# A change to a kernel

A Trainium2 kernel in Tile for eight cores. Each change is traced through the code before it is run; then its result is given, and at the end why.

## The inputs

From the reference program:

~~~python
kernel_name = 'mk_prb_d1_jaxref_r4_564115'
~~~

The reference program's inputs, by name, type and shape, before any split over the cores:

~~~text
L0_attn_x: bfloat16 [8, 1024, 256]
L0_attn_Wq: bfloat16 [256, 256]
L0_attn_bq: bfloat16 [256]
L0_attn_Wk: bfloat16 [256, 256]
L0_attn_bk: bfloat16 [256]
L0_attn_Wv: bfloat16 [256, 256]
L0_attn_bv: bfloat16 [256]
L0_attn_Wo: bfloat16 [256, 256]
L0_attn_bo: bfloat16 [256]
L0_attn_g1: bfloat16 [256]
L0_attn_b1: bfloat16 [256]
L0_attn_W1: bfloat16 [256, 1024]
L0_attn_c1: bfloat16 [1024]
L0_attn_W2: bfloat16 [1024, 256]
L0_attn_c2: bfloat16 [256]
L0_attn_g2: bfloat16 [256]
L0_attn_b2: bfloat16 [256]
L0_ffn_gate_w: bfloat16 [8, 256]
L0_ffn_expert_w: bfloat16 [8, 256, 256]
~~~

## The kernel

This version passes the check below. Parts that the changes do not touch are left out, as marked.

~~~python
import ml_dtypes
import numpy as np
from concourse import bass, mybir
from concourse.libnrt import (
    PhysicalAddress,
    get_dma_mask_from_physical,
    logical_to_physical_core_id,
)
BF = mybir.dt.bfloat16
F32 = mybir.dt.float32
I32 = mybir.dt.int32
U32 = mybir.dt.uint32
ALU = mybir.AluOpType
ACTF = mybir.ActivationFunctionType
AX = mybir.AxisListType
S, D, H, HD, FFN, E, NT = 1024, 256, 16, 16, 1024, 8, 8
WIN = 160
PAD = 64
EPS = 1e-5
RANGE = 60
PRO = (64, 0)
def input_shard_spec():
    return {"L0_attn_x": (("core_a", "core_b", "hbm"), None, None)}
def _tables(nc):
    p = np.arange(128)[:, None]
    c = np.arange(32)[None, :]
    first = np.zeros((128, 128), np.float32)
    first[0] = 1.0
    tab = np.concatenate(
        [
            np.eye(128),
            c >= p % 32,
            c <= p % 32,
            first,
            np.broadcast_to(E - np.arange(E), (128, E)),
            (p % 64) // 16 == np.arange(4)[None, :],
            p < np.arange(128)[None, :],
            np.ones((128, 128)),
            np.broadcast_to(128 * np.arange(8), (128, 8)),
            np.broadcast_to(128 * np.tril(np.ones((8, 8)), -1).reshape(-1), (128, 64)),
            np.broadcast_to(np.arange(16), (128, 16)),
        ],
        axis=1,
    )
    return nc.inline_tensor(tab.astype(ml_dtypes.bfloat16), name="tab")
def _band(nc):
    d = np.arange(640)[None, :] - 256 - np.arange(128)[:, None]
    return nc.inline_tensor(np.where(np.abs(d) <= 64, 0.0, -1e30).astype(np.float32), name="band")
def kernel(tc, ins, outs):
    nc = tc.nc
    out = outs[0]
    x = ins["L0_attn_x"]
    V, A, P, PE, SP = nc.vector, nc.scalar, nc.gpsimd, nc.tensor, nc.sync
    from contextlib import ExitStack
    es = ExitStack()
    with es:
        cp = es.enter_context(tc.sbuf_pool(name="const", bufs=1))
        wk = es.enter_context(tc.sbuf_pool(name="work", bufs=3))
        ps_s = es.enter_context(tc.psum_pool(name="ps_s", bufs=2))
        ps_m = es.enter_context(tc.psum_pool(name="ps_m", bufs=2))
        ps_av = es.enter_context(tc.psum_pool(name="ps_av", bufs=2))
        es.enter_context(tc.manual_schedule(engines={mybir.EngineType.Pool, mybir.EngineType.SP}))
        def ct(shape, dt, name):
            return cp.tile(shape, dt, name=name)
        def zero(eng, ap):
            eng.memset(ap.bitcast(F32), 0.0)
# ... lines 67 to 69 left out
        A.dma_start(out=tab[:], in_=_tables(nc)[:, :])
        for c in range(4):
            SP.dma_start(out=xt[:, 2 * c : 2 * c + 2, :], in_=xv[:, 2 * c : 2 * c + 2, :])
        def load_w(name, kt, n, eng):
            t = ct([128, kt, n], BF, name)
            eng.dma_start(out=t[:], in_=ins[name][:, :].rearrange("(k p) n -> p k n", p=128))
            return t
        ident = tab[:, 0:128]
        tri = tab[:, 128:192].rearrange("p (a c) -> p a c", a=2)
        firstrow = tab[:, 192:320]
# ... lines 80 to 86 left out
        Wq = load_w("L0_attn_Wq", 2, D, A)
        Wv = load_w("L0_attn_Wv", 2, D, SP)
        def load_pp(name, k):
            t = ct([128, k], BF, name + "_b")
            SP.dma_start(out=t[:], in_=ins[name][:].rearrange("(k p) -> p k", p=128))
            return t
        def load_bc(name):
            t = ct([128, D], BF, name + "_r")
            SP.dma_start(out=t[:], in_=ins[name][:].partition_broadcast(128))
            return t
        def load_row(name):
            t = ct([1, D], BF, name + "_r")
            SP.dma_start(out=t[:], in_=ins[name][:].unsqueeze(0))
            return t
        bqb = load_pp("L0_attn_bq", 2)
        Wo = load_w("L0_attn_Wo", 2, D, SP)
        bvb = load_pp("L0_attn_bv", 2)
        bo = load_row("L0_attn_bo")
        gw = ct([E, D], BF, "gw")
        SP.dma_start(out=gw[:], in_=ins["L0_ffn_gate_w"][:, :])
        ew = ct([128, E, 2, D], BF, "ew")
        ewv = ins["L0_ffn_expert_w"][:, :, :].rearrange("e (f p) h -> p e f h", p=128)
        for c in range(2):
            SP.dma_start(out=ew[:, 4 * c : 4 * c + 4], in_=ewv[:, 4 * c : 4 * c + 4])
        W1 = load_w("L0_attn_W1", 2, FFN, SP)
        b1b = load_pp("L0_attn_b1", 2)
        g1b = load_pp("L0_attn_g1", 2)
# ... lines 114 to 117 left out
        g2 = load_bc("L0_attn_g2")
        W2 = load_w("L0_attn_W2", 8, D, SP)
        kx = ct([128, 2, 2, 16, 4, 32], BF, "kx")
        vs = ct([128, 4, NT, 4, 17], BF, "vs")
        vbdf = [ct([128, 4352], BF, f"vbd{hf}") for hf in range(2)]
        vbd = [v[:].rearrange("p (i s t g d) -> p i s t g d", i=4, s=4, t=4, g=4) for v in vbdf]
        qT = ct([128, 2, S + 2 * PAD], BF, "qT")
        nhalf = ct([128, 8], F32, "nhalf")
        epst = ct([128, 1], F32, "epst")
# ... lines 127 to 132 left out
        es_at = ExitStack()
        atp = es_at.enter_context(tc.sbuf_pool(name="attn", bufs=1))
        NPT = 4
        PT = [atp.tile([128, 2, 4, 576], BF, name=f"PT{i}") for i in range(NPT)]
# ... lines 137 to 158 left out
        NJ = 15
        xs = nc.dram_tensor("xs", [NJ * 128, D], BF)
        ys = nc.dram_tensor("ys", [NJ * 128, D], BF)
        SP.dma_start(out=xs[:, :].rearrange("(j p) d -> p j d", p=128),
                     in_=wz[:, 0:D].unsqueeze(1).to_broadcast([128, NJ, D]))
        wps = ps_av.tile([128, 512], F32, name="av")
        for n in range(26):
            PE.matmul(wps[:], lhsT=wz[:, 0:128], rhs=wz[:], start=True, stop=True)
        mv0 = [wk.tile([128, 2, 2], F32, name=f"mv0{c}") for c in range(4)]
        sds = {}
        def ln0_stats(c):
            for j in range(2):
                st = wk.tile([128, 6], F32, name="st0")
                V.bn_stats(out=st[:], in_=xt[:, 2 * c + j, :])
                V.bn_aggr(out=mv0[c][:, j, :], in_=st[:])
            sds[c] = wk.tile([128, 2], F32, name="sd")
            A.activation(sds[c][:], mv0[c][:, :, 1], ACTF.Sqrt, bias=epst[:])
            if c == 3:
                A.activation(dummy[:, 2:4], sds[c][:], ACTF.Exp, scale=-1.0)
        def ln0_apply(c):
            V.reciprocal(out=mv0[c][:, :, 1], in_=sds[c][:])
            tp = ps_m.tile([128, 2, 256], BF, name="mm")
# ... lines 181 to 192 left out
        def proj(hf):
            cs = slice(512 * hf, 512 * hf + 512)
            for pt in range(2):
                pk = ps_s.tile([128, 2, 512], F32, name="s")
# ... lines 197 to 200 left out
                kT = wk.tile([128, 16, 32], BF, name="kT")
# ... lines 202 to 206 left out
        def vproj(t):
            pv = ps_av.tile([128, 4, 4, 16], F32, name="av")
            for k in range(2):
                PE.matmul(pv[:], lhsT=xnT[:, k, 128 * t : 128 * t + 128],
                          rhs=Wv[:, k, :].rearrange("p (g i d) -> p i g d", g=4, i=4),
                          start=k == 0, stop=k == 1)
            if t % 2:
                A.copy(vs[:, :, t, :, 0:16], pv[:])
            else:
                V.tensor_copy(vs[:, :, t, :, 0:16], pv[:])
        vdram = [nc.dram_tensor(f"vdram{hf}", [128, 1088], BF) for hf in range(2)]
        def vspread(hf):
            ts = slice(4 * hf, 4 * hf + 4)
            SP.dma_start(out=vdram[hf].rearrange("p (i t n) -> p i t n", i=4, t=4),
                         in_=vs[:, :, ts].rearrange("p i t g d -> p i t (g d)"))
            for i in range(4):
                SP.dma_start(
                    out=vbd[hf][32 * i : 32 * i + 32, i].rearrange("j s t g d -> j s (t g d)"),
                    in_=vdram[hf].rearrange("(s j) (i n) -> j i s n", s=4, i=4)[:, i])
# ... lines 226 to 230 left out
        xsb = ct([128, NJ, D], BF, "xsb")
        def gate_scores():
            gp = ps_m.tile([128, 2, E], BF, name="mm")
# ... lines 234 to 236 left out
            sc = ps_m.tile([128, NT, E], F32, name="mm")
# ... lines 238 to 241 left out
            scs = wk.tile([128, NT, E], F32, name="scs")
            V.tensor_copy(scs[:], sc[:])
            mx = wk.tile([128, NT], F32, name="mx")
            V.tensor_reduce(out=mx[:], in_=scs[:], axis=AX.X, op=ALU.max)
            eq = wk.tile([128, NT, E], F32, name="eq")
# ... lines 247 to 249 left out
            code = wk.tile([128, NT], F32, name="code")
            V.tensor_reduce(out=code[:], in_=eq[:], axis=AX.X, op=ALU.max)
            V.tensor_tensor(out=oh[:, 0:NT, :], in0=code[:].unsqueeze(2).to_broadcast([128, NT, E]), in1=eb, op=ALU.is_equal)
        def gate_sort():
            rk = ps_m.tile([128, NT + 1, E], F32, name="mm")
# ... lines 255 to 258 left out
            rks = wk.tile([128, NT + 1, E], F32, name="rks")
            V.tensor_copy(rks[:], rk[:])
            w = wk.tile([128, 16, E], F32, name="gw0")
            tl = wk.tile([128, E], F32, name="tl")
# ... lines 263 to 265 left out
            bs = wk.tile([128, E], F32, name="bs")
            V.tensor_tensor(out=w[:, 0:E, :], in0=below, in1=tl[:].unsqueeze(1).to_broadcast([128, E, E]), op=ALU.mult)
            V.tensor_reduce(out=bs[:], in_=w[:, 0:E, :], axis=AX.X, op=ALU.add)
            po = wk.tile([128, NT, E], F32, name="po")
            V.tensor_tensor(out=po[:], in0=rks[:, 0:NT, :], in1=bs[:].unsqueeze(1).to_broadcast([128, NT, E]), op=ALU.add)
            V.tensor_tensor(out=po[:], in0=po[:], in1=oh[:, 0:NT, :], op=ALU.mult)
            pos = wk.tile([128, NT], F32, name="pos")
# ... lines 273 to 282 left out
            en = wk.tile([1, E], F32, name="en")
# ... lines 284 to 287 left out
            te = wk.tile([1, 16], F32, name="te")
# ... lines 289 to 291 left out
        def load_sorted():
            for h in range(2):
                js = slice(8 * h, min(8 * h + 8, NJ))
                SP.dma_start(out=xsb[:, js, :], in_=xs[:, :].rearrange("(j p) d -> p j d", p=128)[:, js])
        weT = ct([128, E, 2, D], BF, "weT")
        xnb = ct([128, NT, D], BF, "xnb")
        base = ct([128, NT, D], BF, "base")
        c1f = ct([128, 8], F32, "c1f")
        W1g = ct([128, 2, FFN], BF, "W1g")
        dg1 = ct([128, 2, 128], BF, "dg1")
        def fold_wo():
            ro = wk.tile([128, D], BF, name="ro")
            rp = ps_m.tile([128, D], F32, name="mm")
            for k in range(2):
                PE.matmul(rp[:], lhsT=bvb[:, k : k + 1].to_broadcast([128, 128]), rhs=Wo[:, k, :],
                          start=k == 0, stop=False)
            PE.matmul(rp[:], lhsT=firstrow[0:1, :], rhs=bo[:], start=False, stop=True)
            A.copy(ro[:], rp[:])
            V.tensor_tensor(out=xnb[:], in0=xn[:], in1=ro[:].unsqueeze(1).to_broadcast([128, NT, D]), op=ALU.add)
        def fold_w1():
            c1p = ps_m.tile([128, 8], F32, name="mm")
            for f in range(8):
                for k in range(2):
                    PE.matmul(c1p[:, f : f + 1], lhsT=W1[:, k, 128 * f : 128 * f + 128], rhs=b1b[:, k : k + 1],
                              start=k == 0, stop=k == 1)
            V.tensor_tensor(out=c1f[:], in0=c1p[:], in1=c1[:], op=ALU.add)
            for k in range(2):
                V.tensor_scalar_mul(W1g[:, k, :], W1[:, k, :], g1[:, k : k + 1])
                V.tensor_scalar_mul(dg1[:, k, :], ident, g1[:, k : k + 1])
        def we_transpose(e):
            tp = ps_m.tile([128, 2, D], BF, name="mm")
            for k in range(2):
                for f in range(2):
                    PE.transpose(tp[:, k, 128 * f : 128 * f + 128], ew[:, e, f, 128 * k : 128 * k + 128], ident)
            if e % 2:
                A.copy(weT[:, e], tp[:])
            else:
                V.tensor_copy(weT[:, e], tp[:])
        def base_all():
            V.tensor_tensor(out=base[:], in0=xn[:], in1=xt[:], op=ALU.add)
            V.tensor_tensor(out=base[:], in0=base[:], in1=b2[:].unsqueeze(1).to_broadcast([128, NT, D]), op=ALU.add)
        n1T = ct([128, 2, S], BF, "n1T")
        rec = ct([128, NT, H], F32, "rec")
        obs, ots, us, mvs = {}, {}, {}, {}
        def pwin(tb, pr):
            return PT[tb % NPT][:, pr].rearrange("p g (k c) -> p g k c", c=288)[:, :, :, PRO[pr] : PRO[pr] + WIN]
        def scores(tb, pr, pt):
            v = pwin(tb, pr)
            sp = ps_s.tile([128, 2, 512], F32, name="s")
            for kk in range(2):
                kb = 4 * tb + 2 * pr + kk
                w0 = 32 * kb
                for rr in range(2):
                    PE.matmul(
                        sp[:, rr, WIN * kk : WIN * kk + WIN],
                        lhsT=kx[64 * rr : 64 * rr + 64, kb // 16, pt, kb % 16].rearrange("p i j -> p (i j)"),
                        rhs=qT[64 * rr : 64 * rr + 64, pt, w0 : w0 + WIN],
                        start=True, stop=True,
                    )
            A.activation(v[:, 2 * pt : 2 * pt + 2],
                         sp[:, :, 0 : 2 * WIN].rearrange("p r (k c) -> p r k c", c=WIN),
                         ACTF.Exp, scale=0.25)
        def mask(tb, pr):
            v = pwin(tb, pr)
            for a in range(2):
                V.tensor_tensor(
                    out=v[:, :, :, 128 * a : 128 * a + 32], in0=v[:, :, :, 128 * a : 128 * a + 32],
                    in1=tri[:, a, :].unsqueeze(1).unsqueeze(1).to_broadcast([128, 4, 2, 32]), op=ALU.mult)
        def attend(t, g, av):
            kbs = list(range(max(0, 4 * t - 2), min(31, 4 * t + 5) + 1))
            for n, kb in enumerate(kbs):
                tb, kk = kb // 4, kb % 4
                half = t - (tb - 1 if kk < 2 else tb)
                c0 = 256 * (kk % 2) + 128 * half
                PE.matmul(av[:, g], lhsT=PT[tb % NPT][:, kk // 2, g, c0 : c0 + 128],
                          rhs=vbd[kb // 16][:, :, kb % 4, kb // 4 % 4, g, :], start=n == 0, stop=n == len(kbs) - 1)
        def norm(t, av):
            avv = av[:].rearrange("p g i d -> p (g i) d")
            V.reciprocal(out=rec[:, t, :].unsqueeze(2), in_=avv[:, :, 16:17])
            obs[t] = wk.tile([128, H, HD], BF, name="ob")
            V.tensor_tensor(out=obs[t][:], in0=avv[:, :, 0:16],
                            in1=rec[:, t, :].unsqueeze(2).to_broadcast([128, H, HD]), op=ALU.mult)
        def o_transpose(t):
            tp = ps_m.tile([128, 2, 128], BF, name="mm")
            ob = obs[t][:].rearrange("p h d -> p (h d)")
            for k in range(2):
                PE.transpose(tp[:, k, :], ob[:, 128 * k : 128 * k + 128], ident)
            ots[t] = wk.tile([128, 2, 128], BF, name="OT")
            A.copy(ots[t][:], tp[:])
        def o_proj(t):
            pa = ps_m.tile([128, D], F32, name="mm")
            for k in range(2):
                PE.matmul(pa[:], lhsT=ots[t][:, k, :], rhs=Wo[:, k, :], start=k == 0, stop=k == 1)
            us[t] = wk.tile([128, D], F32, name="u")
            V.tensor_tensor(out=us[t][:], in0=pa[:], in1=xnb[:, t, :], op=ALU.add)
            st = wk.tile([128, 6], F32, name="st1")
            mvs[t] = wk.tile([128, 2], F32, name="mv1")
            V.bn_stats(out=st[:], in_=us[t][:])
            V.bn_aggr(out=mvs[t][:], in_=st[:])
            V.tensor_scalar_add(mvs[t][:, 1:2], mvs[t][:, 1:2], EPS)
            P.tensor_tensor(out=mvs[t][:, 1:2], in0=mvs[t][:, 1:2], in1=nhalf[:, 0:1], op=ALU.pow)
        n1s = {}
        def ln1(t):
            n1s[t] = wk.tile([128, D], BF, name="n1")
            V.tensor_scalar(out=n1s[t][:], in0=us[t][:], scalar1=mvs[t][:, 0:1], scalar2=mvs[t][:, 1:2],
                            op0=ALU.subtract, op1=ALU.mult)
        def n1_transpose(t):
            th = ps_m.tile([128, 2, 128], BF, name="mm")
            for k in range(2):
                PE.transpose(th[:, k, :], n1s[t][:, 128 * k : 128 * k + 128], ident)
            A.copy(n1T[:, :, 128 * t : 128 * t + 128], th[:])
        moe = ct([128, NT, D], BF, "moe")
        ysb = ct([128, NJ, D], BF, "ysb")
        xsTs = {}
        regs = []
        def load_experts():
            _, vals = nc.values_load_multi_w_load_instructions(
                tei[0:1, 0:NJ], engines=[mybir.EngineType.PE], min_val=0, max_val=E - 1,
                skip_runtime_bounds_check_because="clamped to E - 1 above, and a sum of 0/1 flags is not negative")
            regs.extend(vals)
        def job_transpose(j):
            tp = ps_m.tile([128, 2, 128], BF, name="mm")
            for k in range(2):
                PE.transpose(tp[:, k, :], xsb[:, j, 128 * k : 128 * k + 128], ident)
            xsTs[j] = wk.tile([128, 2, 128], BF, name="xsT")
            A.copy(xsTs[j][:], tp[:])
        def job_matmul(j):
            pm = ps_m.tile([128, D], F32, name="mm")
            for k in range(2):
                PE.matmul(pm[:], lhsT=xsTs[j][:, k, :], rhs=weT[:, bass.ds(regs[j], 1), k, :],
                          start=k == 0, stop=k == 1)
            V.tensor_copy(ysb[:, j, :], pm[:])
        def expert_out():
            SP.dma_start(out=ys[:, :].rearrange("(j p) d -> p j d", p=128), in_=ysb[:])
        def expert_gather(t):
            P.indirect_dma_start(
                out=moe[:, t, :], out_offset=None,
                in_=ys[:, :], in_offset=bass.IndirectOffsetOnAxis(ap=posi[:, t : t + 1], axis=0))
        ln0_stats(0)
        ln0_stats(1)
# ... lines 432 to 448 left out
        for tb in range(2):
            for pr in range(2):
                for pt in range(2):
                    scores(tb, pr, pt)
                mask(tb, pr)
                if tb == 1 and pr == 0:
                    fold_wo()
        jobs = list(range(NJ))
        pend = []
        def job_step():
            if jobs:
                j = jobs.pop(0)
                job_transpose(j)
                pend.append(j)
            if len(pend) > 1 or (pend and not jobs):
                job_matmul(pend.pop(0))
        okc = ct([128, NT], F32, "okc")
        flag = ct([1, 1], I32, "flag")
        def guard_tile(t):
            lo = wk.tile([128, H], F32, name="lo")
            V.tensor_single_scalar(lo[:], rec[:, t, :], 2.0**-RANGE, op=ALU.is_ge)
            V.scalar_tensor_tensor(out=lo[:], in0=rec[:, t, :], scalar=2.0**RANGE, in1=lo[:],
                                   op0=ALU.is_le, op1=ALU.mult)
            V.tensor_reduce(out=okc[:, t : t + 1], in_=lo[:], axis=AX.X, op=ALU.add)
        def guard_flag():
            okb = wk.tile([128, NT], BF, name="okb")
            V.tensor_copy(okb[:], okc[:])
            cnt = ps_m.tile([1, NT], F32, name="mm")
            PE.matmul(cnt[:], lhsT=ones[:, 0:1], rhs=okb[:], start=True, stop=True)
            cs = wk.tile([1, 1], F32, name="cs")
            V.tensor_reduce(out=cs[:], in_=cnt[:], axis=AX.X, op=ALU.add)
            V.tensor_copy(flag[:], cs[:])
        GT = ct([128, 4, 8, 256], BF, "GT")
        def ffn1(c):
            for f2 in range(4):
                pf = ps_s.tile([128, 2, 512], F32, name="s")
                for w in range(2):
                    f = 2 * f2 + w
                    for k in range(2):
                        PE.matmul(pf[:, w, 0:256], lhsT=W1g[:, k, 128 * f : 128 * f + 128],
                                  rhs=n1T[:, k, 256 * c : 256 * c + 256], start=k == 0, stop=k == 1)
                for w in range(2):
                    f = 2 * f2 + w
                    A.activation(GT[:, c, f, :], pf[:, w, 0:256], ACTF.Gelu_apprx_tanh, bias=c1f[:, f : f + 1])
        def safe_attention(chunks):
            with tc.sbuf_pool(name="safe", bufs=1) as sf:
                bias = sf.tile([128, 640], F32, name="bias")
                A.dma_start(out=bias[:], in_=_band(nc)[:, :])
                qc = sf.tile([128, 128], BF, name="qc")
                kc = sf.tile([128, 3, 4, 32], BF, name="kc")
                vc = sf.tile([128, 3, 2, 17], BF, name="vc")
                bc = sf.tile([128, 384], F32, name="bc")
                sc = sf.tile([128, 2, 384], F32, name="sc")
                mx = sf.tile([128, 2], F32, name="smx")
                pb = sf.tile([128, 2, 384], BF, name="pb")
                pT = sf.tile([128, 2, 384], BF, name="pT")
                rc = sf.tile([128, 2], F32, name="rc")
                ob = sf.tile([128, 4, 4, HD], BF, name="sob")
                oT = sf.tile([128, 2, 128], BF, name="soT")
                u = sf.tile([128, D], F32, name="su")
                st = sf.tile([128, 6], F32, name="sst")
                mv = sf.tile([128, 2], F32, name="smv")
                n1 = sf.tile([128, D], BF, name="sn1")
                def bound(v, hi):
                    return v.with_bounds(min_val=0, max_val=hi)
                with tc.For_i(0, NT, 1) as t:
                    T0 = bound(t - ((t + 7) >> 3) - ((t + 1) >> 3), NT - 3)
                    V.tensor_copy(bc[:], bias[:, bass.ds(bound((T0 - t) * 128 + 256, 256), 384)])
                    with tc.For_i(0, 8, 1) as n:
                        pt, i = bound(n >> 2, 1), bound(n % 4, 3)
                        V.tensor_copy(qc[:], qT[:, bass.ds(pt, 1), bass.ds(t * 128 + PAD, 128)]
                                      .rearrange("p o q -> p (o q)"))
                        for c in range(3):
                            Tc = T0 + c
                            V.tensor_copy(kc[:, c], kx[:, bass.ds(bound(Tc >> 2, 1), 1), bass.ds(pt, 1),
                                                       bass.ds(bound((Tc % 4) * 4, 12), 4), bass.ds(i, 1), :]
                                          .rearrange("p a b k i j -> p (a b k) (i j)"))
                        V.tensor_copy(vc[:], vs[:, bass.ds(i, 1), bass.ds(T0, 3), bass.ds(bound(pt * 2, 2), 2), :]
                                      .rearrange("p o t g d -> p (o t) g d"))
                        sp = ps_s.tile([128, 2, 512], F32, name="s")
                        for rr in range(2):
                            rows = slice(64 * rr, 64 * rr + 64)
                            PE.matmul(sp[:, rr, 0:384], lhsT=qc[rows], rhs=kc[rows], start=True, stop=True)
                        V.scalar_tensor_tensor(out=sc[:], in0=sp[:, :, 0:384], scalar=0.25,
                                               in1=bc[:].unsqueeze(1).to_broadcast([128, 2, 384]),
                                               op0=ALU.mult, op1=ALU.add)
                        V.tensor_reduce(out=mx[:], in_=sc[:], axis=AX.X, op=ALU.max)
                        V.tensor_tensor(out=sc[:], in0=sc[:],
                                        in1=mx[:].unsqueeze(2).to_broadcast([128, 2, 384]), op=ALU.subtract)
                        A.activation(pb[:], sc[:], ACTF.Exp)
                        tp = ps_m.tile([128, 2, 384], BF, name="mm")
                        for rr in range(2):
                            for c in range(3):
                                cs = slice(128 * c, 128 * c + 128)
                                PE.transpose(tp[:, rr, cs], pb[:, rr, cs], ident)
                        V.tensor_copy(pT[:], tp[:])
                        av = ps_av.tile([128, 2, 17], F32, name="av")
                        for rr in range(2):
                            for c in range(3):
                                PE.matmul(av[:, rr], lhsT=pT[:, rr, 128 * c : 128 * c + 128],
                                          rhs=vc[:, c, rr, :], start=c == 0, stop=c == 2)
                        V.reciprocal(out=rc[:].unsqueeze(2), in_=av[:, :, 16:17])
                        V.tensor_tensor(out=ob[:, bass.ds(bound(pt * 2, 2), 2), bass.ds(i, 1), :]
                                        .rearrange("p g o d -> p g (o d)"), in0=av[:, :, 0:16],
                                        in1=rc[:].unsqueeze(2).to_broadcast([128, 2, HD]), op=ALU.mult)
                    tp = ps_m.tile([128, 2, 128], BF, name="mm")
                    obf = ob[:].rearrange("p g i d -> p (g i d)")
                    for k in range(2):
                        PE.transpose(tp[:, k, :], obf[:, 128 * k : 128 * k + 128], ident)
                    V.tensor_copy(oT[:], tp[:])
                    pa = ps_m.tile([128, D], F32, name="mm")
                    for k in range(2):
                        PE.matmul(pa[:], lhsT=oT[:, k, :], rhs=Wo[:, k, :], start=k == 0, stop=k == 1)
                    V.tensor_tensor(out=u[:], in0=pa[:], in1=xnb[:, bass.ds(t, 1), :].rearrange("p o d -> p (o d)"), op=ALU.add)
                    V.bn_stats(out=st[:], in_=u[:])
                    V.bn_aggr(out=mv[:], in_=st[:])
                    V.tensor_scalar_add(mv[:, 1:2], mv[:, 1:2], EPS)
                    P.tensor_tensor(out=mv[:, 1:2], in0=mv[:, 1:2], in1=nhalf[:, 0:1], op=ALU.pow)
                    V.tensor_scalar(out=n1[:], in0=u[:], scalar1=mv[:, 0:1], scalar2=mv[:, 1:2],
                                    op0=ALU.subtract, op1=ALU.mult)
                    th = ps_m.tile([128, 2, 128], BF, name="mm")
                    for k in range(2):
                        PE.transpose(th[:, k, :], n1[:, 128 * k : 128 * k + 128], ident)
                    V.tensor_copy(n1T[:, :, bass.ds(t * 128, 128)], th[:])
                if chunks:
                    n1c = sf.tile([128, 2, 256], BF, name="n1c")
                    w1c = sf.tile([128, 2, 128], BF, name="w1c")
                    b1c = sf.tile([128, 1], F32, name="b1c")
                    with tc.For_i(0, 8 * chunks, 1) as n:
                        c, f = bound(n >> 3, chunks - 1), bound(n % 8, 7)
                        V.tensor_copy(n1c[:], n1T[:, :, bass.ds(bound(c * 256, 256 * chunks - 256), 256)])
                        V.tensor_copy(w1c[:], W1g[:, :, bass.ds(bound(f * 128, 896), 128)])
                        V.tensor_copy(b1c[:], c1f[:, bass.ds(f, 1)])
                        pf = ps_m.tile([128, 256], F32, name="mm")
                        for k in range(2):
                            PE.matmul(pf[:], lhsT=w1c[:, k, :], rhs=n1c[:, k], start=k == 0, stop=k == 1)
                        A.activation(GT[:, bass.ds(c, 1), bass.ds(f, 1), :].rearrange("p a b n -> p (a b n)"), pf[:],
                                     ACTF.Gelu_apprx_tanh, bias=b1c[:])
        for t in range(NT + 2):
            if t < NT:
                av = ps_av.tile([128, 4, 4, 17], F32, name="av")
            if t == 3:
                load_experts()
            for h in range(2):
                if t + 2 < NT:
                    scores(t + 2, h, 0)
                    scores(t + 2, h, 1)
                if h == 0 and 1 <= t <= NT:
                    o_transpose(t - 1)
                if t < NT:
                    attend(t, 2 * h, av)
                if h == 0 and 1 <= t <= NT:
                    o_proj(t - 1)
                if h == 1 and 2 <= t:
                    ln1(t - 2)
                if t < 4:
                    we_transpose(2 * t + h)
                if t == 4 and h == 0:
                    fold_w1()
                if t == 5 and h == 0:
                    base_all()
                if t + 2 < NT:
                    mask(t + 2, h)
                if t >= 3:
                    job_step()
                if t < NT:
                    attend(t, 2 * h + 1, av)
                if t >= 3:
                    job_step()
            if 2 <= t:
                n1_transpose(t - 2)
            if t >= 7:
                ffn1(t - 7)
            if t < NT:
                norm(t, av)
                guard_tile(t)
                if t == NT - 1:
                    guard_flag()
        while jobs or pend:
            job_step()
        expert_out()
        es_at.close()
        good = nc.values_load(flag[0:1, 0:1], min_val=0, max_val=S * H,
                              skip_runtime_bounds_check_because="a sum of S * H flags that are 0 or 1")
        with tc.If(good < S * H):
            safe_attention(3)
        fin = ct([128, NT, D], BF, "fin")
        recv = nc.dram_tensor("recv", [128, 8, NT, D], BF)
        def rest_of(t):
            V.tensor_tensor(out=base[:, t, :], in0=base[:, t, :], in1=moe[:, t, :], op=ALU.add)
        parts = [[0, 1], [2, 3], [4, 5], [6], [7]]
        mv2, p2s = {}, {}
        def ffn2_mm(c):
            tiles = parts[c]
            n = len(tiles)
            mv2[c] = mv = wk.tile([128, 2, 2], F32, name="mv2")
            p2s[c] = []
            for j, t in enumerate(tiles):
                p2 = (ps_av if c % 2 else ps_m).tile([128, D], F32, name="av" if c % 2 else "mm")
                p2s[c].append(p2)
                PE.matmul(p2[:], lhsT=firstrow[0:1, :], rhs=cb1[:], start=True, stop=False)
                for k in range(2):
                    PE.matmul(p2[:, 128 * k : 128 * k + 128], lhsT=n1T[:, k, 128 * t : 128 * t + 128],
                              rhs=dg1[:, k, :], start=False, stop=False)
                for f in range(8):
                    PE.matmul(p2[:], lhsT=GT[:, t // 2, f, 128 * (t % 2) : 128 * (t % 2) + 128], rhs=W2[:, f, :],
                              start=False, stop=f == 7)
                st = wk.tile([128, 6], F32, name="st2")
                V.bn_stats(out=st[:], in_=p2[:])
                V.bn_aggr(out=mv[:, j, :], in_=st[:])
            V.tensor_scalar_add(mv[:, 0:n, 1], mv[:, 0:n, 1], EPS)
        def ffn2_pow(c):
            n = len(parts[c])
            P.tensor_tensor(out=mv2[c][:, 0:n, 1], in0=mv2[c][:, 0:n, 1], in1=nhalf[:, 0:n], op=ALU.pow)
        def ffn2_fin(c):
            tiles, mv = parts[c], mv2[c]
            n = len(tiles)
            for t in tiles:
                rest_of(t)
            for j, t in enumerate(tiles):
                n2 = wk.tile([128, D], BF, name="n2")
                if j:
                    nm = wk.tile([128, 1], F32, name="nm")
                    V.scalar_tensor_tensor(out=nm[:], in0=mv[:, j, 0:1], scalar=-1.0, in1=mv[:, j, 1:2],
                                           op0=ALU.mult, op1=ALU.mult)
                    A.activation(n2[:], p2s[c][j][:], ACTF.Identity, scale=mv[:, j, 1:2], bias=nm[:])
                else:
                    V.tensor_scalar(out=n2[:], in0=p2s[c][j][:], scalar1=mv[:, j, 0:1], scalar2=mv[:, j, 1:2],
                                    op0=ALU.subtract, op1=ALU.mult)
                V.tensor_tensor(out=n2[:], in0=n2[:], in1=g2[:], op=ALU.mult)
                V.tensor_tensor(out=fin[:, t, :], in0=n2[:], in1=base[:, t, :], op=ALU.add)
            SP.dma_start(out=out[0].rearrange("(t p) d -> p t d", p=128)[:, tiles[0] : tiles[0] + n],
                         in_=fin[:, tiles[0] : tiles[0] + n])
        def gather(cc, c):
            tiles = parts[c]
            ts = slice(tiles[0], tiles[-1] + 1)
            for arm in tc.SwitchCoreId([mybir.EngineType.Pool, mybir.EngineType.SP], n=256):
                node = arm.logical // 128
                r = arm.logical % 8
                lead = arm.logical % 128 - r
                dst = logical_to_physical_core_id(lead, node, trn_type="TRN2")
                if r == 0:
                    total = 0
                    for q in range(1, 8):
                        src = logical_to_physical_core_id(lead + q, node, trn_type="TRN2")
                        total += bin(get_dma_mask_from_physical(src, dst)).count("1")
                    cc.wait_inc(cc.sems[c], total, acquire=[recv[:, :, ts]])
                    for t in tiles:
                        SP.dma_start(
                            out=out[1:8].rearrange("q (t p) d -> p t q d", p=128)[:, t],
                            in_=recv[:, 1:8, t])
                else:
                    pa = PhysicalAddress.from_phys(dst)
                    mask = get_dma_mask_from_physical(arm.pa.phys, dst)
                    cc.remote_dma(
                        recv[:, r, ts], fin[:, ts],
                        remote_sem=cc.sems[c], pid=pa.pnc, routing_id=pa.rid, dma_engine_mask=mask)
        with tc.collective(replica_groups=[list(range(8))], shared_outs=[recv[:]], sems=len(parts)) as cc:
            cc.wait_entry_barrier(synchronizes=[recv[:]])
            for t in range(4):
                expert_gather(t)
            ffn2_mm(0)
            ffn2_pow(0)
            for t in range(4, 8):
                expert_gather(t)
            ffn2_mm(1)
            ffn2_pow(1)
            ffn2_fin(0)
            gather(cc, 0)
            ffn1(3)
            ffn2_mm(2)
            ffn2_pow(2)
            ffn2_fin(1)
            gather(cc, 1)
            ffn2_mm(3)
            ffn2_mm(4)
            ffn2_pow(3)
            ffn2_fin(2)
            gather(cc, 2)
            ffn2_fin(3)
            ffn2_pow(4)
            gather(cc, 3)
            ffn2_fin(4)
            gather(cc, 4)
~~~

## The check

Each version is built for the chip and then run in the instruction-level simulator with its race detector on. The run must end, and the outputs must be finite and agree with the reference within bounds. A version can fail by a data race, a semaphore race, a deadlock, NaN or inf, wrong values, a read of memory that it has not written, or a refusal by the build. The simulator fills memory that was never written with NaN and refuses most reads of bytes that still belong to an earlier tile. Tile gives a tile its slot at its first write; tiles of one tag take their slots in the order in which the code first writes them, while other ready work may be reordered; a deadlock over slots is found when the kernel is built.

## Change 1, to the kernel above

~~~diff
--- before.py
+++ after.py
@@ -45,7 +45,7 @@
     return nc.inline_tensor(tab.astype(ml_dtypes.bfloat16), name="tab")
 def _band(nc):
     d = np.arange(640)[None, :] - 256 - np.arange(128)[:, None]
-    return nc.inline_tensor(np.where(np.abs(d) <= 64, 0.0, -1e30).astype(np.float32), name="band")
+    return nc.inline_tensor(np.where(np.abs(d) <= 64, 0.0, -1e30).astype(ml_dtypes.bfloat16), name="band")
 def kernel(tc, ins, outs):
     nc = tc.nc
     out = outs[0]
@@ -409,20 +409,25 @@
                 tei[0:1, 0:NJ], engines=[mybir.EngineType.PE], min_val=0, max_val=E - 1,
                 skip_runtime_bounds_check_because="clamped to E - 1 above, and a sum of 0/1 flags is not negative")
             regs.extend(vals)
-        def job_transpose(j):
-            tp = ps_m.tile([128, 2, 128], BF, name="mm")
-            for k in range(2):
-                PE.transpose(tp[:, k, :], xsb[:, j, 128 * k : 128 * k + 128], ident)
-            xsTs[j] = wk.tile([128, 2, 128], BF, name="xsT")
-            A.copy(xsTs[j][:], tp[:])
-        def job_matmul(j):
-            pm = ps_m.tile([128, D], F32, name="mm")
-            for k in range(2):
-                PE.matmul(pm[:], lhsT=xsTs[j][:, k, :], rhs=weT[:, bass.ds(regs[j], 1), k, :],
-                          start=k == 0, stop=k == 1)
-            V.tensor_copy(ysb[:, j, :], pm[:])
-        def expert_out():
-            SP.dma_start(out=ys[:, :].rearrange("(j p) d -> p j d", p=128), in_=ysb[:])
+        def job_transpose(p):
+            n = min(2, NJ - 2 * p)
+            tp = ps_m.tile([128, 2, 2, 128], BF, name="mm")
+            for q in range(n):
+                for k in range(2):
+                    PE.transpose(tp[:, q, k, :], xsb[:, 2 * p + q, 128 * k : 128 * k + 128], ident)
+            xsTs[p] = wk.tile([128, 2, 2, 128], BF, name="xsT")
+            A.copy(xsTs[p][:, 0:n], tp[:, 0:n])
+        def job_matmul(p):
+            n = min(2, NJ - 2 * p)
+            pm = ps_m.tile([128, 2, D], F32, name="mm")
+            for q in range(n):
+                for k in range(2):
+                    PE.matmul(pm[:, q], lhsT=xsTs[p][:, q, k, :], rhs=weT[:, bass.ds(regs[2 * p + q], 1), k, :],
+                              start=k == 0, stop=k == 1)
+            V.tensor_copy(ysb[:, 2 * p : 2 * p + n, :], pm[:, 0:n])
+            if p in (3, 7):
+                js = slice(8 * (p // 4), 2 * p + n)
+                SP.dma_start(out=ys[:, :].rearrange("(j p) d -> p j d", p=128)[:, js], in_=ysb[:, js])
         def expert_gather(t):
             P.indirect_dma_start(
                 out=moe[:, t, :], out_offset=None,
@@ -453,7 +458,7 @@
                 mask(tb, pr)
                 if tb == 1 and pr == 0:
                     fold_wo()
-        jobs = list(range(NJ))
+        jobs = list(range(8))
         pend = []
         def job_step():
             if jobs:
@@ -478,6 +483,7 @@
             cs = wk.tile([1, 1], F32, name="cs")
             V.tensor_reduce(out=cs[:], in_=cnt[:], axis=AX.X, op=ALU.add)
             V.tensor_copy(flag[:], cs[:])
+        band = _band(nc)
         GT = ct([128, 4, 8, 256], BF, "GT")
         def ffn1(c):
             for f2 in range(4):
@@ -492,31 +498,35 @@
                     A.activation(GT[:, c, f, :], pf[:, w, 0:256], ACTF.Gelu_apprx_tanh, bias=c1f[:, f : f + 1])
         def safe_attention(chunks):
             with tc.sbuf_pool(name="safe", bufs=1) as sf:
-                bias = sf.tile([128, 640], F32, name="bias")
-                A.dma_start(out=bias[:], in_=_band(nc)[:, :])
-                qc = sf.tile([128, 128], BF, name="qc")
-                kc = sf.tile([128, 3, 4, 32], BF, name="kc")
+                ef = ew[:].rearrange("p e f h -> p (e f h)")
+                bc = ef[:, 0:768].bitcast(F32)
+                u = ef[:, 768:1280].bitcast(F32)
+                kc = ef[:, 1280:1664].rearrange("p (c b j) -> p c b j", c=3, b=4)
+                qc = ef[:, 1664:1792]
+                ob = ef[:, 1792:2048].rearrange("p (g i d) -> p g i d", g=4, i=4)
+                oT = ef[:, 2048:2304].rearrange("p (k q) -> p k q", k=2)
+                n1 = ef[:, 2304:2560]
+                n1c = ef[:, 2560:3072].rearrange("p (k q) -> p k q", k=2)
+                w1c = ef[:, 3072:3328].rearrange("p (k q) -> p k q", k=2)
+                xf = xsb[:].rearrange("p j d -> p (j d)")
+                sc = xf[:, 0:1536].bitcast(F32).rearrange("p (r n) -> p r n", r=2)
+                pb = xf[:, 1536:2304].rearrange("p (r n) -> p r n", r=2)
+                pT = xf[:, 2304:3072].rearrange("p (r n) -> p r n", r=2)
+                bias = xf[:, 3072:3712]
+                A.dma_start(out=bias, in_=band[:, :])
                 vc = sf.tile([128, 3, 2, 17], BF, name="vc")
-                bc = sf.tile([128, 384], F32, name="bc")
-                sc = sf.tile([128, 2, 384], F32, name="sc")
                 mx = sf.tile([128, 2], F32, name="smx")
-                pb = sf.tile([128, 2, 384], BF, name="pb")
-                pT = sf.tile([128, 2, 384], BF, name="pT")
                 rc = sf.tile([128, 2], F32, name="rc")
-                ob = sf.tile([128, 4, 4, HD], BF, name="sob")
-                oT = sf.tile([128, 2, 128], BF, name="soT")
-                u = sf.tile([128, D], F32, name="su")
                 st = sf.tile([128, 6], F32, name="sst")
                 mv = sf.tile([128, 2], F32, name="smv")
-                n1 = sf.tile([128, D], BF, name="sn1")
                 def bound(v, hi):
                     return v.with_bounds(min_val=0, max_val=hi)
                 with tc.For_i(0, NT, 1) as t:
                     T0 = bound(t - ((t + 7) >> 3) - ((t + 1) >> 3), NT - 3)
-                    V.tensor_copy(bc[:], bias[:, bass.ds(bound((T0 - t) * 128 + 256, 256), 384)])
+                    V.tensor_copy(bc, bias[:, bass.ds(bound((T0 - t) * 128 + 256, 256), 384)])
                     with tc.For_i(0, 8, 1) as n:
                         pt, i = bound(n >> 2, 1), bound(n % 4, 3)
-                        V.tensor_copy(qc[:], qT[:, bass.ds(pt, 1), bass.ds(t * 128 + PAD, 128)]
+                        V.tensor_copy(qc, qT[:, bass.ds(pt, 1), bass.ds(t * 128 + PAD, 128)]
                                       .rearrange("p o q -> p (o q)"))
                         for c in range(3):
                             Tc = T0 + c
@@ -529,19 +539,19 @@
                         for rr in range(2):
                             rows = slice(64 * rr, 64 * rr + 64)
                             PE.matmul(sp[:, rr, 0:384], lhsT=qc[rows], rhs=kc[rows], start=True, stop=True)
-                        V.scalar_tensor_tensor(out=sc[:], in0=sp[:, :, 0:384], scalar=0.25,
-                                               in1=bc[:].unsqueeze(1).to_broadcast([128, 2, 384]),
+                        V.scalar_tensor_tensor(out=sc, in0=sp[:, :, 0:384], scalar=0.25,
+                                               in1=bc.unsqueeze(1).to_broadcast([128, 2, 384]),
                                                op0=ALU.mult, op1=ALU.add)
-                        V.tensor_reduce(out=mx[:], in_=sc[:], axis=AX.X, op=ALU.max)
-                        V.tensor_tensor(out=sc[:], in0=sc[:],
+                        V.tensor_reduce(out=mx[:], in_=sc, axis=AX.X, op=ALU.max)
+                        V.tensor_tensor(out=sc, in0=sc,
                                         in1=mx[:].unsqueeze(2).to_broadcast([128, 2, 384]), op=ALU.subtract)
-                        A.activation(pb[:], sc[:], ACTF.Exp)
+                        A.activation(pb, sc, ACTF.Exp)
                         tp = ps_m.tile([128, 2, 384], BF, name="mm")
                         for rr in range(2):
                             for c in range(3):
                                 cs = slice(128 * c, 128 * c + 128)
                                 PE.transpose(tp[:, rr, cs], pb[:, rr, cs], ident)
-                        V.tensor_copy(pT[:], tp[:])
+                        V.tensor_copy(pT, tp[:])
                         av = ps_av.tile([128, 2, 17], F32, name="av")
                         for rr in range(2):
                             for c in range(3):
@@ -552,86 +562,36 @@
                                         .rearrange("p g o d -> p g (o d)"), in0=av[:, :, 0:16],
                                         in1=rc[:].unsqueeze(2).to_broadcast([128, 2, HD]), op=ALU.mult)
                     tp = ps_m.tile([128, 2, 128], BF, name="mm")
-                    obf = ob[:].rearrange("p g i d -> p (g i d)")
+                    obf = ob.rearrange("p g i d -> p (g i d)")
                     for k in range(2):
                         PE.transpose(tp[:, k, :], obf[:, 128 * k : 128 * k + 128], ident)
-                    V.tensor_copy(oT[:], tp[:])
+                    V.tensor_copy(oT, tp[:])
                     pa = ps_m.tile([128, D], F32, name="mm")
                     for k in range(2):
                         PE.matmul(pa[:], lhsT=oT[:, k, :], rhs=Wo[:, k, :], start=k == 0, stop=k == 1)
-                    V.tensor_tensor(out=u[:], in0=pa[:], in1=xnb[:, bass.ds(t, 1), :].rearrange("p o d -> p (o d)"), op=ALU.add)
-                    V.bn_stats(out=st[:], in_=u[:])
+                    V.tensor_tensor(out=u, in0=pa[:], in1=xnb[:, bass.ds(t, 1), :].rearrange("p o d -> p (o d)"), op=ALU.add)
+                    V.bn_stats(out=st[:], in_=u)
                     V.bn_aggr(out=mv[:], in_=st[:])
                     V.tensor_scalar_add(mv[:, 1:2], mv[:, 1:2], EPS)
                     P.tensor_tensor(out=mv[:, 1:2], in0=mv[:, 1:2], in1=nhalf[:, 0:1], op=ALU.pow)
-                    V.tensor_scalar(out=n1[:], in0=u[:], scalar1=mv[:, 0:1], scalar2=mv[:, 1:2],
+                    V.tensor_scalar(out=n1, in0=u, scalar1=mv[:, 0:1], scalar2=mv[:, 1:2],
                                     op0=ALU.subtract, op1=ALU.mult)
                     th = ps_m.tile([128, 2, 128], BF, name="mm")
                     for k in range(2):
                         PE.transpose(th[:, k, :], n1[:, 128 * k : 128 * k + 128], ident)
                     V.tensor_copy(n1T[:, :, bass.ds(t * 128, 128)], th[:])
                 if chunks:
-                    n1c = sf.tile([128, 2, 256], BF, name="n1c")
-                    w1c = sf.tile([128, 2, 128], BF, name="w1c")
                     b1c = sf.tile([128, 1], F32, name="b1c")
                     with tc.For_i(0, 8 * chunks, 1) as n:
                         c, f = bound(n >> 3, chunks - 1), bound(n % 8, 7)
-                        V.tensor_copy(n1c[:], n1T[:, :, bass.ds(bound(c * 256, 256 * chunks - 256), 256)])
-                        V.tensor_copy(w1c[:], W1g[:, :, bass.ds(bound(f * 128, 896), 128)])
+                        V.tensor_copy(n1c, n1T[:, :, bass.ds(bound(c * 256, 256 * chunks - 256), 256)])
+                        V.tensor_copy(w1c, W1g[:, :, bass.ds(bound(f * 128, 896), 128)])
                         V.tensor_copy(b1c[:], c1f[:, bass.ds(f, 1)])
                         pf = ps_m.tile([128, 256], F32, name="mm")
                         for k in range(2):
                             PE.matmul(pf[:], lhsT=w1c[:, k, :], rhs=n1c[:, k], start=k == 0, stop=k == 1)
                         A.activation(GT[:, bass.ds(c, 1), bass.ds(f, 1), :].rearrange("p a b n -> p (a b n)"), pf[:],
                                      ACTF.Gelu_apprx_tanh, bias=b1c[:])
-        for t in range(NT + 2):
-            if t < NT:
-                av = ps_av.tile([128, 4, 4, 17], F32, name="av")
-            if t == 3:
-                load_experts()
-            for h in range(2):
-                if t + 2 < NT:
-                    scores(t + 2, h, 0)
-                    scores(t + 2, h, 1)
-                if h == 0 and 1 <= t <= NT:
-                    o_transpose(t - 1)
-                if t < NT:
-                    attend(t, 2 * h, av)
-                if h == 0 and 1 <= t <= NT:
-                    o_proj(t - 1)
-                if h == 1 and 2 <= t:
-                    ln1(t - 2)
-                if t < 4:
-                    we_transpose(2 * t + h)
-                if t == 4 and h == 0:
-                    fold_w1()
-                if t == 5 and h == 0:
-                    base_all()
-                if t + 2 < NT:
-                    mask(t + 2, h)
-                if t >= 3:
-                    job_step()
-                if t < NT:
-                    attend(t, 2 * h + 1, av)
-                if t >= 3:
-                    job_step()
-            if 2 <= t:
-                n1_transpose(t - 2)
-            if t >= 7:
-                ffn1(t - 7)
-            if t < NT:
-                norm(t, av)
-                guard_tile(t)
-                if t == NT - 1:
-                    guard_flag()
-        while jobs or pend:
-            job_step()
-        expert_out()
-        es_at.close()
-        good = nc.values_load(flag[0:1, 0:1], min_val=0, max_val=S * H,
-                              skip_runtime_bounds_check_because="a sum of S * H flags that are 0 or 1")
-        with tc.If(good < S * H):
-            safe_attention(3)
         fin = ct([128, NT, D], BF, "fin")
         recv = nc.dram_tensor("recv", [128, 8, NT, D], BF)
         def rest_of(t):
@@ -703,30 +663,81 @@
                     cc.remote_dma(
                         recv[:, r, ts], fin[:, ts],
                         remote_sem=cc.sems[c], pid=pa.pnc, routing_id=pa.rid, dma_engine_mask=mask)
+        def step(t):
+            if t < NT:
+                av = ps_av.tile([128, 4, 4, 17], F32, name="av")
+            if t == 3:
+                load_experts()
+            for h in range(2):
+                if t + 2 < NT:
+                    scores(t + 2, h, 0)
+                    scores(t + 2, h, 1)
+                if h == 0 and 1 <= t <= NT:
+                    o_transpose(t - 1)
+                if t < NT:
+                    attend(t, 2 * h, av)
+                if h == 0 and 1 <= t <= NT:
+                    o_proj(t - 1)
+                if h == 1 and 2 <= t:
+                    ln1(t - 2)
+                if t < 4:
+                    we_transpose(2 * t + h)
+                if t == 4 and h == 0:
+                    fold_w1()
+                if t == 5 and h == 0:
+                    base_all()
+                if t + 2 < NT:
+                    mask(t + 2, h)
+                if 3 <= t <= 6:
+                    job_step()
+                if t < NT:
+                    attend(t, 2 * h + 1, av)
+            if 2 <= t:
+                n1_transpose(t - 2)
+            if t < NT:
+                norm(t, av)
+                guard_tile(t)
+            if t == NT - 1:
+                guard_flag()
+        for t in range(7):
+            step(t)
         with tc.collective(replica_groups=[list(range(8))], shared_outs=[recv[:]], sems=len(parts)) as cc:
             cc.wait_entry_barrier(synchronizes=[recv[:]])
+            step(7)
+            ffn1(0)
             for t in range(4):
                 expert_gather(t)
+            step(8)
+            ffn1(1)
+            for t in range(4, 6):
+                expert_gather(t)
+            step(9)
+            for t in range(6, 8):
+                expert_gather(t)
+            ffn1(2)
+            good = nc.values_load(flag[0:1, 0:1], min_val=0, max_val=S * H,
+                                  skip_runtime_bounds_check_because="a sum of S * H flags that are 0 or 1")
+            with tc.If(good < S * H):
+                safe_attention(3)
             ffn2_mm(0)
             ffn2_pow(0)
-            for t in range(4, 8):
-                expert_gather(t)
             ffn2_mm(1)
+            ffn2_fin(0)
             ffn2_pow(1)
-            ffn2_fin(0)
             gather(cc, 0)
             ffn1(3)
+            ffn2_fin(1)
+            gather(cc, 1)
             ffn2_mm(2)
             ffn2_pow(2)
-            ffn2_fin(1)
-            gather(cc, 1)
+            ffn2_fin(2)
             ffn2_mm(3)
             ffn2_mm(4)
+            gather(cc, 2)
             ffn2_pow(3)
-            ffn2_fin(2)
-            gather(cc, 2)
             ffn2_fin(3)
             ffn2_pow(4)
             gather(cc, 3)
             ffn2_fin(4)
             gather(cc, 4)
+        es_at.close()
~~~

### Trace

1. The hunks, in order.
- `_band` becomes bfloat16. It feeds only `bias`.
- The expert jobs are paired. `tp` is `[128, 2, 2, 128]` BF and `pm` is `[128, 2, D]` F32, both of tag "mm". `xsT` doubles to 1024 B. `expert_out` is gone, and its DMA moves into `job_matmul` under `p in (3, 7)`.
- `jobs` goes from `range(NJ)` to `range(8)`; the body of `job_step` is untouched.
- `band = _band(nc)` is built once, outside the branch.
- In `safe_attention` most tiles become views of `ew` and `xsb`.
- The main loop, the drain `while jobs or pend`, the `expert_out()` call and the early `es_at.close()` are removed.
- `step(t)` is added: 0 to 6 run before the collective, 7 to 9 inside it, mixed with `ffn1`, the gathers and the guard branch. The tail is reordered and `es_at.close()` comes last.

2. Band dtype. `A.dma_start(out=bias, in_=band[:, :])` copies `[128, 640]` bf16 into `xf[:, 3072:3712]`, which is 640 bf16 elements, so no cast is asked of a HWDGE queue. The value -1e30 lies in bf16's exponent range. `V.tensor_copy(bc, bias[...])` widens to F32. This closes.

3. Paired jobs, shapes. `tp` takes 2·2·128·2 = 1024 B and `pm` takes 2·256·4 = 2048 B, exactly one bank. Can the start of the q = 1 group spoil q = 0 in that bank? The Trainium skill's PSUM page says a starting matmul clears the has-written bits of the whole bank but not the data. Group q = 0 has finished both its k matmuls before q = 1 starts, and matmuls complete in program order, so its sums stand.

For p = 7, `n = min(2, 15 - 14)` = 1. The register index is 14, inside the 15 loaded, and the slice is `ysb[:, 14:15]`. The copies read only `0:n`, so the unwritten half of `tp` is not touched.

4. Output DMAs. At p = 3, `js = slice(0, 8)`: jobs 0 to 7, written by pairs 0 to 3. At p = 7, `js = slice(8, 15)`: jobs 8 to 14, written by pairs 4 to 7. Together they cover all 1920 rows of `ys`, provided `job_matmul(3)` and `job_matmul(7)` are both called.

5. Are both called? In `step` the only call is `if 3 <= t <= 6: job_step()`, once per h. The old second call after the odd `attend` is absent. That gives 4·2 = 8 calls. Running `job_step`:
- Call 1 (t=3, h=0): pops 0, pend = [0], jobs has 7 left; `len(pend) > 1` is false and `not jobs` is false. No matmul.
- Call 2 (t=3, h=1): pops 1, pend = [0, 1]; matmul 0.
- Call 5 (t=5, h=0): pops 4; matmul 3, so the first DMA goes out.
- Call 8 (t=6, h=1): pops 7, jobs is empty, pend = [6, 7]; the single `if` runs `job_matmul(pend.pop(0))`, which is 6. pend = [7].

A ninth call would be needed for matmul 7. The old drain `while jobs or pend: job_step()` would have made that call, and it is deleted. `step(7)`, `step(8)` and `step(9)` fail `3 <= t <= 6`. So `job_matmul(7)` never runs.

6. Consequence. The DMA for `js = slice(8, 15)` sits inside `job_matmul(7)`, so it is never issued. Rows 1024 to 1919 of `ys` are written by nobody. The only other zero-fill shown is of `xs`, not `ys`. Pairs 4 to 6 do reach `ysb`, but only the missing DMA would carry jobs 8 to 13 out.

7. Do the gathers touch those rows? `expert_gather(t)` reads `ys` at `posi[:, t : t + 1]` for all 1024 tokens. The lines that form `posi` are partly left out. The shown ones give per-expert counts, tile offsets in units of 128, and 15 job slots, the worst case for eight groups padded to 128. Tokens fit into the first eight tiles only if every expert's count is a multiple of 128. Drawn inputs hardly ever give that, so several groups spill past row 1023.

Those tokens fetch never-written DRAM, which the simulator holds as NaN. Then `rest_of` adds `moe` to `base`, `ffn2_fin` adds `base` into `fin`, and `fin` goes to `out`. NaN reaches the output.

8. Does any build or order fault come earlier? The gathers sit on Pool after the first `ys` DMA, and Tile tracks the DRAM tensor, so the written rows are ordered. PSUM slots in the tail: `ffn2_mm(0)` holds both "mm" slots and `ffn2_mm(1)` both "av" slots. `ffn2_fin(0)` and `ffn2_fin(1)` release them before `ffn2_mm(2)` takes "mm" again. `ffn2_fin(2)` precedes `ffn2_mm(3)` (one "av") and `ffn2_mm(4)` (one "mm"). No cycle.

9. `n1T` order. `ffn1(0)` follows `step(7)`, whose `n1_transpose(5)` has passed tiles 0 and 1. `ffn1(2)` follows `step(9)`, needing tiles 4 and 5. `ffn1(3)` follows the branch and reads tiles 6 and 7. The order holds.

10. Scratch views. `ew` is last read by `we_transpose(7)` at t = 3, and `xsb` by `job_transpose(7)` at t = 6, both before the branch. The `ew` ranges run 0, 768, 1280, 1664, 1792, 2048, 2304, 2560, 3072 to 3328 without overlap, inside 4096. The `xsb` ranges end at 3712, inside 3840. As views of live tiles they are tracked. These places are sound.

11. Space. `attn` (4·9216 B) now stays open under the `safe` pool, which has shrunk to small tiles, and `xsT` adds 3·512 B. The hidden allocations prevent a total, so nothing is claimed from it.

12. Weighing. The missing ninth `job_step` is certain on every schedule: the last pair's matmul and the second `ys` store do not exist in the program. The read is a DRAM gather of rows filled with NaN, which is likelier to surface as NaN in `moe` or the output than as a refused read, though the latter is the nearest alternative. The forecast is failure by NaN.

Verdict before the run: it produces NaN or inf (chance of passing: 4 in 100).

### Result

The version produced NaN or inf.

~~~text
concourse.bass_interp.WorkerFailure: Worker process crashed during simulation: 1 (exit code 1), 2 (exit code 1), 5 (exit code 1), 6 (exit code 1), 8 (exit code 1)
Worker 1 raised bass_rust.NonfiniteError: ys has 12800 nan elements, 39.0625% of the runs that the gather moves
(The other workers' errors are in this exception's `raised`, and on stderr.)
~~~

## Trying a fix

Steps 5 and 6 found this fault: pair 7 is never multiplied, so rows 1024 to 1919 of `ys` are never stored. One gather moves 128 rows of 256 elements, 32768; worker 1's 12800 NaN elements are 50 such rows, 39.0625%.

~~~diff
--- before.py
+++ after.py
@@ -702,4 +702,6 @@
         for t in range(7):
             step(t)
+        while jobs or pend:
+            job_step()
         with tc.collective(replica_groups=[list(range(8))], shared_outs=[recv[:]], sems=len(parts)) as cc:
             cc.wait_entry_barrier(synchronizes=[recv[:]])
~~~

After eight calls `jobs` is empty and `pend` is [7], so the loop runs once: it multiplies jobs 14 and stores slots 8 to 14, ahead of every gather in program order. One further "mm" tile is taken and released by its copy, and no SBUF tile is added. What remains is a fault behind the NaN, in the reordered tail, the sends or the guard branch; the slot and order checks of steps 8 to 10 find none. Chance of passing: 88 in 100.

The patched version passed the check.

The run confirms the cause: with pair 7's matmul and store back, the gather finds no NaN; the patched version was not run on a chip. The patch cures the fault and keeps the paired jobs, the two stores and the steps moved into the collective. It gives up only the removal of the drain loop, which now stands before the collective. Each kept hunk passed only together with the others.

## Why change 1 failed

The rule comes from the code: `job_step` runs a matmul only when `len(pend) > 1` or when `pend and not jobs`, so each pair's matmul trails its transpose by one call, and n pairs, for n of two or more, need n + 1 calls. Before the change, the main loop made 28 calls (t = 3 to 9, two values of h, two calls each) where 15 jobs need 16, so `while jobs or pend:` found nothing left to do, and `expert_out()` stored all of `ysb` after it. The change cut the calls to 8, where 8 pairs need 9, and also removed the loop that would have made the ninth.

On a chip (not run) there would be harm, and the checker is not alone in objecting: the code never stores those expert results, so the gathered tokens would take whatever that DRAM held.

The trace in hindsight. Step 5 decided it. The end of step 7 and the place named in step 12 do not hold: the run stopped at the gather's read of `ys`, before any NaN reached `moe` or the output. Step 7 rested on the partly left-out lines that form `posi`, and on the guess that expert counts are hardly ever all multiples of 128; the message settles it, since the gather did point into unwritten rows. It also settles step 12's doubt between NaN and a refused read. Steps 8 to 10 concern the reordered tail and the scratch views, and the patched version, which keeps them, bears them out under the check, as far as it ran them: nothing printed shows that the run entered the guard branch that uses the scratch views. Step 11 claimed no total.

To carry over. When a change removes the drain of a software pipeline whose consumer trails its producer, or cuts the calls that advance it, count the remaining calls until the pending list is empty, and see which store hangs on the last one.
